# A change to a kernel

A Trainium2 kernel in raw Bass for eight cores. Each change is traced through the code before it is run; then its result is given, and at the end why.

## The inputs

The reference program's inputs, by name, type and shape, before any split over the cores:

~~~text
x: float32 [2, 512, 128]
cond_1024: float32 [2, 128]
L0_cond_w_q: float32 [128, 128]
L0_cond_b_q: float32 [128]
L0_cond_w_k: float32 [128, 128]
L0_cond_b_k: float32 [128]
L0_cond_w_v: float32 [128, 128]
L0_cond_b_v: float32 [128]
L0_cond_w_o: float32 [128, 128]
L0_cond_b_o: float32 [128]
L0_cond_w_f1: float32 [128, 512]
L0_cond_b_f1: float32 [512]
L0_cond_w_f2: float32 [512, 128]
L0_cond_b_f2: float32 [128]
L0_cond_w_ada: float32 [128, 768]
L0_cond_b_ada: float32 [768]
L0_ffn_wqkv: float32 [2, 128, 1536]
L0_ffn_q_scale: float32 [2, 64]
L0_ffn_k_scale: float32 [2, 64]
L0_ffn_wo: float32 [2, 512, 128]
L0_ffn_ln_g: float32 [2, 128]
L0_ffn_ln_b: float32 [2, 128]
L0_ffn_w1: float32 [2, 128, 682]
L0_ffn_b1: float32 [2, 682]
L0_ffn_w2: float32 [2, 341, 128]
L0_ffn_b2: float32 [2, 128]
~~~

## The kernel

This version passes the check below. Parts that the changes do not touch are left out, as marked.

~~~python
import math
from contextlib import ExitStack
import concourse.bass as bass
from concourse import mybir
F32 = mybir.dt.float32
F16 = mybir.dt.float16
BF16 = mybir.dt.bfloat16
I32 = mybir.dt.int32
ALU = mybir.AluOpType
ACT = mybir.ActivationFunctionType
AXX = mybir.AxisListType.X
P = 128
# ... lines 13 to 17 left out
EPS = 1e-7
MAX_TANH = 0.99998998641967773438
MAX_ARTANH = 0.5 * math.log((1 + MAX_TANH) / (1 - MAX_TANH))
EXP_SCALE_BITS = 12
# ... lines 22 to 24 left out
SMALL_NORM = 1 / 32
SMALL_RATIO = math.atanh(SMALL_NORM) / SMALL_NORM
# ... lines 27 to 32 left out
FF_CHUNKS = FF // P
# ... lines 34 to 36 left out
PACKS = {
# ... lines 38 to 40 left out
    "post": (("w_o", DIM), ("b_o", DIM), ("w_f1", FF), ("b_f1", FF_CHUNKS), ("w_f2", FF_CHUNKS * DIM), ("b_f2", DIM)),
# ... lines 42 to 45 left out
def adaln_ffn_kernel(nc, x, ada_pack, eye_pack, pre_pack, post_pack, local_pack, layer_pack, out):
    S, D = x.shape
    T = S // P
    TQ = LOCAL_TILES
    SQ = TQ * P
    H, HD, G = HEADS, D // HEADS, GROUPS
    FC = FF_CHUNKS
# ... lines 53 to 59 left out
    UNITS = [(g, 0, SQ) for g in range(G - 1)] + [(G - 1, t * P, P) for t in range(TQ)]
    NU = len(UNITS)
    NS = NU * T
    with ExitStack() as ctx:
        def sb(name, shape, dt=F32):
            return ctx.enter_context(nc.sbuf_tensor(name, shape, dt))
        bank = ctx.enter_context(nc.psum_tensor("bank", [P, 8, 512], F32))
        def bk(i, n=512, at=0):
            return bank[:, i, at:at + n]
# ... lines 69 to 83 left out
        w_f1, b_f1, b_f2 = parts["w_f1"], parts["b_f1"], parts["b_f2"]
        w_f2 = parts["w_f2"].rearrange("p (c n) -> p c n", c=FC)
# ... lines 86 to 113 left out
        x_in = sb("x_in", [P, T, D])
        cond_rep = sb("cond_rep", [P, P])
        ada_col = sb("ada_col", [P, 2])
        ada_row = sb("ada_row", [P, 4, D])
        bn6 = sb("bn6", [P, T, 12])
        mean_var = sb("mean_var", [P, T, 2])
        sml = sb("sml", [P, 32, T])
# ... lines 121 to 123 left out
        xn = sb("xn", [P, T, D])
# ... lines 125 to 137 left out
        q_pad = sb("q_pad", [P, G, 4, SQ], F16)
        probs = carve(in_attention, "r i n", r=3, i=2, n=512)
        o_raw = sb("o_raw", [P, 2, SQ])
        den_r = sb("den_r", [P, TQ, 4])
        o_tok = sb("o_tok", [P, TQ, H, HD])
        o_T = sb("o_T", [P, SQ])
        a_sb = sb("a_sb", [P, TQ, D])
        w_sb = sb("w_sb", [P, TQ, D])
        junk = sb("junk", [P, 8, D], BF16)
        junk_act = sb("junk_act", [P, 4, D], BF16)
        x_mid = sb("x_mid", [P, TQ, D])
        z_T = sb("z_T", [P, FC, SQ])
        z_sq = sb("z_sq", [P, FC, SQ])
        x_layer = sb("x_layer", [P, DEPTH + 1, TQ, D])
        x_between = sb("x_between", [P, DEPTH, TQ, D])
        hs_T = sb("hs_T", [P, SQ])
        rope_l = [[sb(f"rope_{n}{l}", [P, 2, m]) for n, m in (("q", QN), ("k", SQ))] for l in range(DEPTH)]
        q_terms = carve(in_layers, "r i t", r=PAIRS, i=2, t=QN)
        k_terms = carve(in_layers, "r i t", r=PAIRS, i=2, t=SQ)
        q_sq = carve(in_layers, "r t", r=PAIRS, t=QN)
        k_sq = carve(in_layers, "r t", r=PAIRS, t=SQ)
        k_rot = carve(in_layers, "r t", r=PAIRS, t=SQ)
# ... lines 160 to 164 left out
        k_loc = sb("k_loc", [P, PAIRS, SQ])
# ... lines 166 to 172 left out
        gate_T = sb("gate_T", [P, NH, SQ])
        names = """warm_s x_in_s ada_in eye_in pre_in post_in local_in layer_in_0 layer_in_1 out_s eyes zero_s
        cond_rep_s ada_mm ada_s dve_step ln_num ln_den xn_s xT_mm hT_s hsq_s hn_mm square_s root_s power_s lvar_s lstd_s cut_s ucut_s u_pool qkv_mm u_s usq_s head_s v_s kq_f_s high_s split_s late_split_s
        qT_mm kT_mm qT_act qT_dve kT_act kT_dve scores_mm probs_s pv_mm oraw_s oturn_mm otok_s oT_mm oT_s wo_mm asq_s gated_s tanh_in tanh_s a_s
        h2_s h2T_mm h2T_s z_mm z_s zsq_s zn_mm z2_mm x_s rope_s
# ... lines 178 to 185 left out
        WO, H2T, Z, ZN, Z2 = 7, 4, (0, 1, 2, 3), (6, 7), (4, 5)
# ... lines 187 to 203 left out
        def _(sp):
            sp.dma_start(x_in[:, :, :], x.rearrange("(t p) d -> p t d", p=P)).then_inc(q["x_in_s"], 16)
# ... lines 206 to 217 left out
        def _(pool):
# ... lines 219 to 235 left out
            few_roots(sml[:, 4, 0:T], sml[:, 1, 0:T], 0.5)
# ... lines 237 to 242 left out
            few_roots(sml[:, 4, 0:T], sml[:, 1, 0:T], -0.5)
            pool.wait_ge(q["square_s"], 3)
            few_roots(sml[:, 7, 0:T], sml[:, 6, 0:T], -0.5)
# ... lines 246 to 258 left out
            pool_v.tensor_tensor(ks[:, :, 1:4:2, :], twice(k_f[:, T // 2:]), ks[:, :, 0:3:2, :], ALU.subtract).then_inc(q["late_split_s"], 1)
# ... lines 260 to 266 left out
            few_roots(sml[:, 16:18, 0:TQ], sml[:, 14:16, 0:TQ], -0.5)
            pool.wait_ge(q["square_s"], 5)
            few_roots(sml[:, 4, 0:TQ], sml[:, 1, 0:TQ], 0.5)
            pool.wait_ge(q["square_s"], 6)
            few_roots(sml[:, 4, 0:TQ], sml[:, 1, 0:TQ], -0.5)
            for step in (7, 8):
                pool.wait_ge(q["square_s"], step)
                few_roots(sml[:, 7, 0:TQ], sml[:, 6, 0:TQ], -0.5)
            pool.wait_ge(q["square_s"], 9)
            few_roots(sml[:, 16:18, 0:TQ], sml[:, 14:16, 0:TQ], -0.5)
            for l in range(DEPTH):
# ... lines 278 to 288 left out
                for t in range(TQ):
                    pool.wait_ge(q["lvar_s"], l * TQ + t + 1)
                    pool_v.tensor_tensor(sml[:, 5, t:t + 1], sml[:, 1, t:t + 1], powers[-0.5], ALU.pow).then_inc(q["lstd_s"], 1)
        @block.tensor
        def _(pe):
# ... lines 294 to 307 left out
            for t in range(T):
                pe.wait_ge(q["xn_s"], t + 1)
                tr(bank[:, XT[t // 2], t % 2 * P:(t % 2 + 1) * P], xn[:, t, :], eye_f).then_inc(q["xT_mm"], 1)
# ... lines 311 to 323 left out
            for step, n in ((1, 6), (TQ, 21)):
                pe.wait_ge(q["u_s"], step)
# ... lines 326 to 374 left out
            def heads_T(t):
                pe.wait_ge(q["otok_s"], NU - TQ + t + 1)
                tr(bk(HEADS_T, P, t * P), o_tok[:, t, :, :].rearrange("p h d -> p (h d)"), eye_f).then_inc(q["oT_mm"], 1)
            def project(t):
                pe.wait_ge(q["oT_s"], t + 1)
                mm(bk(WO, P, t * P), o_T[:, t * P:(t + 1) * P], w_o, start=False, stop=True, skip_group_check=True).then_inc(q["wo_mm"], 1)
            for n in range(NS + 4):
                if n < NS:
                    scores(n)
                if n == 1:
                    pe.wait_ge(q["post_in"], 16)
                    for t in range(TQ):
                        mm(bk(WO, P, t * P), eye_f, b_o, start=(t == 0), stop=False, skip_group_check=True)
                    stay_awake(TURN, 2)
                if n > T and n % T == 3:
                    turn(n // T - 1)
                if n == NS + 1:
                    heads_T(0)
                if 2 <= n < NS + 2:
                    weigh(n - 2)
            project(0)
            heads_T(1)
            project(1)
            stay_awake(IDLE, 14)
            pe.wait_ge(q["tanh_in"], 1)
            stay_awake(IDLE, 24)
            pe.wait_ge(q["ln_num"], 2)
            stay_awake(IDLE, 24)
            for t in range(TQ):
                pe.wait_ge(q["h2_s"], t + 1)
                last = tr(bank[:, H2T, t * P:(t + 1) * P], xn[:, t, :], eye_f)
            last.then_inc(q["h2T_mm"], 1)
            pe.wait_ge(q["h2T_s"], 1)
            for c in range(FC):
                mm(bk(Z[c], SQ), w_f1[:, c * P:(c + 1) * P], hT[:, 0:SQ], start=True, stop=True).then_inc(q["z_mm"], 1)
            def z_out(c):
                pe.wait_ge(q["z_s"], c + 1)
                for t in range(TQ):
                    last = mm(bk(Z2[t], D), z_T[:, c, t * P:(t + 1) * P], w_f2[:, c, :], start=(c == 0), stop=(c == FC - 1))
                return last
            def z_norm(c):
                pe.wait_ge(q["zsq_s"], c + 1)
# ... lines 417 to 426 stand in the diff
            pe.wait_ge(q["a_s"], TQ)
            stay_awake(Z[0], 14)
            pe.wait_ge(q["tanh_in"], 2)
            stay_awake(Z[0], 8)
            def tokens_T(l, t):
                pe.wait_ge(q["x_s"], l * TQ + t + 1)
                x_l = x_layer[:, l]
                mm(bk(L_HS[t], P)[0:64], x_l[:, t, 0:64], eye_f, start=True, stop=True, skip_group_check=True)
                last = mm(bk(L_HS[t], P)[64:P], x_l[:, t, 64:D], shift[:, t, :], start=True, stop=(t == 0), skip_group_check=True)
                if t:
                    last = mm(bk(L_HS[t], P)[64:P], x_l[:, t - 1, 64:D], shift[:, 2, :], start=False, stop=True, skip_group_check=True)
                last.then_inc(q["lT_mm"], 1)
            def keys(l, r):
                if r == 0:
                    pe.wait_ge(q[f"layer_in_{l}"], 16)
                    pe.wait_ge(q["lT_act"], l + 1)
                    pe.wait_ge(q["lT_dve"], l + 1)
                for i, w in enumerate((wqkv, wqk_half)):
                    last = mm(bk(L_K[r], SQ, i * SQ), w[l][:, INNER + r * P:INNER + (r + 1) * P], hs_T[:, :], start=True, stop=True)
                last.then_inc(q["lk_mm"], 1)
            def queries(l, r):
                for i, w in enumerate((wqkv, wqk_half)):
                    last = mm(bk(L_Q[r], QN, i * QN), w[l][:, r * P:(r + 1) * P], hs_T[:, WIN:SQ], start=True, stop=True)
                last.then_inc(q["lq_mm"], 1)
            def values(l, t):
                pe.wait_ge(q["lkterms_s"], l * PAIRS + L_K.index(L_V[t]) + 1)
                mm(bk(L_V[t]), hs_T[:, t * P:(t + 1) * P], wqkv[l][:, 2 * INNER:], start=True, stop=True).then_inc(q["lv_mm"], 1)
            def key_norms(l):
                pe.wait_ge(q["lkterms_s"], l * PAIRS + L_K.index(L_KN) + 1)
                for r in range(PAIRS):
                    pe.wait_ge(q["lksq_s"], l * PAIRS + r + 1)
                    for c in range(SQ // WIN):
                        last = mm(bank[32 * c:32 * c + 32, L_KN, 0:WIN], gather[:, r, :], k_sq[:, r, c * WIN:(c + 1) * WIN],
                                  start=(r == 0), stop=(r == PAIRS - 1), skip_group_check=True)
                last.then_inc(q["lkn_mm"], 1)
            def query_norms(l):
                for r in range(PAIRS):
                    pe.wait_ge(q["lqsq_s"], l * PAIRS + r + 1)
                    for c in range(P // 32):
                        at = min(c, NW - 1) * WIN
                        last = mm(bank[32 * c:32 * c + 32, L_KN, WIN:2 * WIN], gather[:, r, :], q_sq[:, r, at:at + WIN],
                                  start=(r == 0), stop=(r == PAIRS - 1), skip_group_check=True)
                last.then_inc(q["lqn_mm"], 1)
            def key_scales(l):
                pe.wait_ge(q["lqterms_s"], (l + 1) * PAIRS)
                pe.wait_ge(q["lqkinv_s"], l + 1)
                for r in range(PAIRS):
                    for c in range(SQ // WIN):
                        rows = slice(32 * c, 32 * c + 32)
                        last = mm(bk(L_KB[c], WIN, r * WIN), spread[rows, r, :], qk_inv[rows, 0:WIN], start=True, stop=True, skip_group_check=True)
# ... lines 477 to 489 left out
            def window_scores(l, j):
                pe.wait_ge(q["lqrot_s"], (l + 1) * PAIRS)
                pe.wait_ge(q["lkeys_s"], l * SQ // WIN + j + 2)
# ... lines 493 to 530 left out
            def shifted(l, t):
# ... lines 532 to 537 left out
            def norm_T(l, t):
                pe.wait_ge(q["lhn_s"], l * TQ + t + 1)
                tr(bk(F_HT[t], P), xn[:, t, :], eye_f).then_inc(q["lhT_mm"], 1)
# ... lines 541 to 545 left out
            def down(l, t):
                for c, (c0, cn) in enumerate(HC):
                    pe.wait_ge(q["lff_s"], (l * TQ + t) * NH + c + 1)
                    last = mm(bk(F_OUT[t], D, SQ), gate_T[0:cn, c, t * P:(t + 1) * P], w2[l][0:cn, c, :], start=(c == 0), stop=(c == NH - 1))
                last.then_inc(q["lf2_mm"], 1)
            pe.wait_ge(q["local_in"], 16)
            for l in range(DEPTH):
# ... lines 553 to 580 left out
                shifted(l, 0)
                tile_out(l, 1)
                stay_awake(F_GATE[0], 2)
                shifted(l, 1)
# ... lines 585 to 594 left out
        def _(act):
            ac = nc.scalar.activation
            def logs(step, n):
                act.wait_ge(q["ln_num"], step)
                ac(sml[:, 2, 0:n], sml[:, 0, 0:n], ACT.Ln, bias=ones_col[:, 0:1], scale=1.0)
                ac(sml[:, 3, 0:n], sml[:, 0, 0:n], ACT.Ln, bias=ones_col[:, 0:1], scale=-1.0).then_inc(q["ln_den"], 1)
            def tanh(step):
                act.wait_ge(q["tanh_in"], step)
                ac(sml[:, 9, 0:TQ], sml[:, 8, 0:TQ], ACT.Tanh).then_inc(q["tanh_s"], 1)
# ... lines 604 to 607 left out
            for half in (1, 0):
                if half == 0:
                    act.wait_ge(q["hT_s"], 1)
                ac(hT_sq[:, half * S // 2:(half + 1) * S // 2], bk(XT[half], S // 2), ACT.Square,
                   scale=ada_col[:, 1:2], bias=ada_col[:, 0:1]).then_inc(q["hsq_s"], 1)
            act.wait_ge(q["cut_s"], 1)
            for t in range(TQ, T):
                act.wait_ge(q["qkv_mm"], t + 1)
                ac(u_kv[:, t, :, :, :].rearrange("p i h d -> p (i h d)"), bk(QKV[t], 2 * D), ACT.Copy, scale=sml[:, 7, t:t + 1]).then_inc(q["ucut_s"], 1)
            for t in range(T):
                if t < TQ:
                    act.wait_ge(q["u_s"], t + 1)
                else:
                    act.wait_ge(q["u_pool"], t - TQ + 1)
                if t < TQ:
                    ac(u_sq[:, t, 2 * D:], u_q[:, t, :, :].rearrange("p h d -> p (h d)"), ACT.Square)
                ac(u_sq[:, t, 0:2 * D], u_kv[:, t, :, :, :].rearrange("p i h d -> p (i h d)"), ACT.Square).then_inc(q["usq_s"], 1)
            nc.scalar.preload_act_table(ACT.Exp)
            act.wait_ge(q["kq_f_s"], 1)
            ac(four(q_split)[:, :, 0:2, :], twice(q_f), ACT.Copy).then_inc(q["high_s"], 1)
            for half in range(T // 2):
                ts_ = slice(2 * half, 2 * half + 2)
                act.wait_ge(q["kq_f_s"], 2 + half)
                ac(four(k_split[:, ts_])[:, :, 0:3:2, :], twice(k_f[:, ts_]), ACT.Copy).then_inc(q["high_s"], 1)
            act.wait_ge(q["zero_s"], 1)
            for t, j in Q_ACT:
                act.wait_ge(q["qT_mm"], t + 1)
                rows = slice(32 * j, 32 * j + 32)
                last = ac(q_pad[rows, :, j, t * P:(t + 1) * P], turned_f16(QT[t])[rows], ACT.Copy)
            last.then_inc(q["qT_act"], 1)
            act.wait_ge(q["kT_mm"], 1)
            ac(k_T[:, :, 0:P], turned_f16(KT[0]), ACT.Copy).then_inc(q["kT_act"], 1)
            for n in range(NS):
                act.wait_ge(q["scores_mm"], n + 1)
                if n >= 3:
                    act.wait_ge(q["pv_mm"], n - 2)
                width = 2 * UNITS[n // T][2]
                ac(probs[:, n % 3, :, 0:width], bank[:, 2 * (n % 2):2 * (n % 2) + 2, 0:width], ACT.Exp,
                   scale=2.0 ** (-2 * EXP_SCALE_BITS) / math.sqrt(HD)).then_inc(q["probs_s"], 1)
            act.wait_ge(q["gated_s"], TQ)
            for t in range(TQ):
                last = ac(junk_act[:, t, :], bank[:, WO, t * P:(t + 1) * P], ACT.Square, accum_out=sml[:, 10, t:t + 1])
            last.then_inc(q["asq_s"], 1)
            tanh(1)
            logs(2, TQ)
# ... lines 653 to 660 stand in the diff
            last.then_inc(q["asq_s"], 1)
            tanh(2)
            def key_squares(l, r):
                act.wait_ge(q["lk_mm"], l * PAIRS + r + 1)
                ac(k_sq[:, r, :], bk(L_K[r], SQ), ACT.Square).then_inc(q["lksq_s"], 1)
            def query_squares(l, r):
                act.wait_ge(q["lq_mm"], l * PAIRS + r + 1)
                ac(q_sq[:, r, :], bk(L_Q[r], QN), ACT.Square).then_inc(q["lqsq_s"], 1)
            def values(l, t):
                act.wait_ge(q["lv_mm"], l * TQ + t + 1)
                ac(v_loc[:, 2 * t, :, 0:LD], bk(L_V[t]).rearrange("p (h d) -> p h d", d=LD), ACT.Copy).then_inc(q["lv_s"], 1)
            def window_exp(l, j):
                act.wait_ge(q["lqinv_s"], l + 1)
                act.wait_ge(q["lmax_s"], l * NW + j + 1)
                to = p_loc[:, j, :, :].rearrange("p r (k c) -> p r k c", k=2)
                if j % 2 == 1:
                    to = to[:, :, ::-1, :]
                S4 = bk(W_S[j]).rearrange("p (r k c) -> p r k c", r=PAIRS, k=2)
                for r in range(PAIRS):
                    ac(to[:, r], S4[:, r], ACT.Exp, bias=less_logit[:, j, r:r + 1],
                       scale=q_inv[:, j * PAIRS + r:j * PAIRS + r + 1]).then_inc(q["lp_s"], 1)
            def window_probs_T(l, j):
                act.wait_ge(q["lpT_mm"], l * NW + j + 1)
                ac(pT_loc[:, j, :, :].rearrange("p r c -> p (r c)"), bk(W_PT[j]), ACT.Copy).then_inc(q["lpT_act"], 1)
            def window_out_T(l, j):
                act.wait_ge(q["loT_mm"], l * NW + j + 1)
                w = j + 1
                ac(oT_loc[:, w // 2, :, :, (w % 2) * WIN:(w % 2 + 1) * WIN],
                   bk(W_OT[j], 2 * P).rearrange("p (r a c) -> p r a c", r=2, a=2), ACT.Copy).then_inc(q["loT_s"], 1)
            def norm_T(l, t):
                act.wait_ge(q["lhT_mm"], l * TQ + t + 1)
                ac(hT[:, t * P:(t + 1) * P], bk(F_HT[t], P), ACT.Identity, scale=ln[l][:, 0:1], bias=ln[l][:, 1:2]).then_inc(q["lhT_act"], 1)
            def gate(l, t):
                act.wait_ge(q["lg_mm"], l * TQ + t + 1)
                for c, (c0, cn) in enumerate(HC):
                    ac(gate_T[0:cn, c, t * P:(t + 1) * P], bank[0:cn, F_GATE[t], c * P:(c + 1) * P], ACT.Gelu,
                       bias=b1[l][0:cn, 1, c:c + 1]).then_inc(q["lgate_s"], 1)
            act.wait_ge(q["zero_s"], 5)
            for l in range(DEPTH):
                act.wait_ge(q["lT_mm"], l * TQ + 1)
                ac(hs_T[:, 0:P], bk(L_HS[0], P), ACT.Copy).then_inc(q["lT_act"], 1)
                for r in range(PAIRS):
# ... lines 703 to 720 left out
        def _(dve):
            v = nc.vector
            chain = [0]
            def mark(ins):
                chain[0] += 1
                ins.then_inc(q["dve_step"], 1)
                return chain[0]
            def after(step):
                dve.wait_ge(q["dve_step"], step)
            def link(ins):
                after(mark(ins))
            def tt(o, a, b, op):
                link(v.tensor_tensor(o, a, b, op))
            def ts(o, a, s1, op0, s2=None, op1=ALU.bypass):
                link(v.tensor_scalar(o, a, s1, s2, op0, op1))
            def stt(o, a, sc, b, op0, op1):
                link(v.scalar_tensor_tensor(o, a, sc, b, op0, op1))
            def rsqrt_parts(y, a, meanwhile=()):
                n = math.prod(a.shape[1:])
                like = a.shape[1:]
                f, u, w = (root[:, i, 0:n] if len(like) == 1 else root[:, i, 0:n].rearrange("p (k t) -> p k t", k=like[0]) for i in range(3))
                ts(y.bitcast(I32), a.bitcast(I32), -0.5, ALU.mult, float(RSQRT_MAGIC), ALU.add)
                if n == TQ:
                    for t in range(TQ):
                        last = v.scalar_tensor_tensor(f[:, t:t + 1], y[:, t:t + 1], y[:, t:t + 1], a[:, t:t + 1], ALU.mult, ALU.mult)
                    link(last)
                else:
                    tt(f, y, y, ALU.mult)
                    tt(f, f, a, ALU.mult)
                for step in meanwhile:
                    step()
                v.scalar_tensor_tensor(u, f, RSQRT_A1, f, ALU.add, ALU.mult)
                stt(w, f, RSQRT_A2, f, ALU.add, ALU.mult)
                return u, w
            def rsqrt(y, a, meanwhile=()):
                u, w = rsqrt_parts(y, a, meanwhile)
                stt(u, u, RSQRT_B1, y, ALU.add, ALU.mult)
                stt(y, w, RSQRT_B2, u, ALU.add, ALU.mult)
            squares = [0]
            def squares_out(ins):
                squares[0] += 1
                ins.then_inc(q["square_s"], 1)
            def roots_in():
                dve.wait_ge(q["root_s"], squares[0])
            def cut(y, signal=None):
                roots_in()
                if signal:
                    v.tensor_scalar(y, y, MAX_ARTANH, 1.0, ALU.mult, ALU.min).then_inc(q[signal], 1)
                    dve.wait_ge(q[signal], 1)
                else:
                    ts(y, y, MAX_ARTANH, ALU.mult, 1.0, ALU.min)
            def moments(src, n, written=None):
                steps = []
                for t in range(n):
                    if written:
                        after(written[t])
                    steps.append(mark(v.bn_stats(bn6[:, t, 0:6], src[:, t, :])))
                for t in range(n):
# ... lines 779 to 810 stand in the diff
            v.memset(ones_col[:, :], 1.0)
            dve.wait_ge(q["x_in_s"], 16)
            moments_at = moments(x_in, T)
            def adaln_columns():
# ... lines 815 to 821 stand in the diff
            dve.wait_ge(q["ada_s"], 1)
            for half in range(2):
                dve.wait_ge(q["xT_mm"], (half + 1) * T // 2)
                if half:
                    dve.wait_ge(q["hsq_s"], 1)
                v.tensor_scalar(hT[:, half * S // 2:(half + 1) * S // 2], bk(XT[half], S // 2), ada_col[:, 1:2], ada_col[:, 0:1],
                                ALU.mult, ALU.add).then_inc(q["hT_s"], 1)
            dve.wait_ge(q["ada_mm"], 2)
            dve.wait_ge(q["pre_in"], 16)
            tt(ada_row[:, :, :].rearrange("p k d -> p (k d)"), bk(ROW), parts["b_row"], ALU.add)
            v.tensor_scalar(ada_row[:, 2, :], ada_row[:, 2, :], 1.0, None, ALU.add)
            dve.wait_ge(q["hn_mm"], 1)
            squares_out(v.tensor_scalar(sml[:, 6, :], bk(NORMS, T, 16), EPS * EPS, None, ALU.max))
            cut(sml[:, 7, :], "cut_s")
            norms = lambda a: a[:, 0:n_heads]
            kv2 = norm2[:, 0:2 * T * H].rearrange("p (t i h) -> p t i h", t=T, i=2)
            q2 = norm2[:, 2 * T * H:n_heads].rearrange("p (t h) -> p t h", t=TQ)
            def head_squares(t):
                dve.wait_ge(q["usq_s"], t + 1)
                last = v.tensor_reduce(kv2[:, t, :, :].rearrange("p i h -> p (i h)"), u_sq[:, t, 0:2 * D].rearrange("p (h d) -> p h d", d=HD), AXX, ALU.add)
                if t < TQ:
                    last = v.tensor_reduce(q2[:, t, :], u_sq[:, t, 2 * D:].rearrange("p (h d) -> p h d", d=HD), AXX, ALU.add)
                return last
            for t in range(TQ):
                dve.wait_ge(q["qkv_mm"], t + 1)
                f = sml[:, 7, t:t + 1]
                if t < TQ:
                    v.scalar_tensor_tensor(u_q[:, t, :, :].rearrange("p h d -> p (h d)"), bk(QKV[t], D, 2 * D), f, b_kvq[:, 2 * D:], ALU.mult, ALU.add)
                v.scalar_tensor_tensor(u_kv[:, t, :, :, :].rearrange("p i h d -> p (i h d)"), bk(QKV[t], 2 * D), f, b_kvq[:, 0:2 * D],
                                       ALU.mult, ALU.add).then_inc(q["u_s"], 1)
            for t in range(T):
                last = head_squares(t)
            link(last)
            link(v.tensor_reduce(norm2[:, n_heads:], norm2[:, 0:n_heads].rearrange("p (i h) -> p i h", h=H), AXX, ALU.add))
            ts(norm2[:, :], norm2[:, :], EPS * EPS, ALU.max)
            rsqrt(factor[:, :], norm2[:, :])
            ts(factor[:, n_heads:], factor[:, n_heads:], RATIO * MAX_ARTANH, ALU.mult, RATIO, ALU.min)
            hf = factor[:, 0:n_heads].rearrange("p (i h) -> p i h", h=H)
            v.scalar_tensor_tensor(hf, hf, MAX_ARTANH, factor[:, n_heads:].unsqueeze(2).to_broadcast([P, n_all, H]),
                                   ALU.mult, ALU.min).then_inc(q["head_s"], 1)
            dve.wait_ge(q["head_s"], 1)
            kv_f = factor[:, 0:2 * T * H].rearrange("p (t i h) -> p t i h", t=T, i=2)
            q_ff = factor[:, 2 * T * H:n_heads].rearrange("p (t h) -> p t h", t=TQ)
            v.scalar_tensor_tensor(q_f[:, :, :, :].rearrange("p t h d -> p (t h) d"), u_q[:, :, :, :].rearrange("p t h d -> p (t h) d"),
                                   2.0 ** EXP_SCALE_BITS, q_ff.rearrange("p t h -> p (t h)").unsqueeze(2).to_broadcast([P, TQ * H, HD]),
                                   ALU.mult, ALU.mult).then_inc(q["kq_f_s"], 1)
            for half in range(T // 2):
                for t in (2 * half, 2 * half + 1):
                    last = v.scalar_tensor_tensor(k_f[:, t, :, :], u_kv[:, t, 0, :, :], 2.0 ** EXP_SCALE_BITS,
                                                  kv_f[:, t, 0, :].unsqueeze(2).to_broadcast([P, H, HD]), ALU.mult, ALU.mult)
                last.then_inc(q["kq_f_s"], 1)
            dve.wait_ge(q["high_s"], 1)
            qs = four(q_split)
            v.tensor_tensor(qs[:, :, 2:4, :], twice(q_f), qs[:, :, 0:2, :], ALU.subtract).then_inc(q["split_s"], 1)
            dve.wait_ge(q["high_s"], 2)
            ks = four(k_split[:, 0:2])
            v.tensor_tensor(ks[:, :, 1:4:2, :], twice(k_f[:, 0:2]), ks[:, :, 0:3:2, :], ALU.subtract).then_inc(q["split_s"], 1)
            dve.wait_ge(q["zero_s"], 1)
            def turned_queries(t):
                dve.wait_ge(q["qT_mm"], t + 1)
                for j in range(4):
                    if (t, j) not in Q_ACT:
                        rows = slice(32 * j, 32 * j + 32)
                        last = v.tensor_copy(q_pad[rows, :, j, t * P:(t + 1) * P], turned_f16(QT[t])[rows])
                last.then_inc(q["qT_dve"], 1)
            for t in range(TQ):
                turned_queries(t)
# ... lines 889 to 894 stand in the diff
                dve.wait_ge(q["oT_mm"], t + 1)
                v.tensor_copy(o_T[:, t * P:(t + 1) * P], bk(HEADS_T, P, t * P)).then_inc(q["oT_s"], 1)
            for u, (g, first, width) in enumerate(UNITS):
                if u == NU - 1:
                    heads_T(0)
                dve.wait_ge(q["pv_mm"], (u + 1) * T)
                if u >= 2:
                    dve.wait_ge(q["oturn_mm"], u - 1)
                v.tensor_copy(o_raw[:, u % 2, 0:width], bk(4 + u % 2, width)).then_inc(q["oraw_s"], 1)
                dve.wait_ge(q["oturn_mm"], u + 1)
                tiles = slice(first // P, (first + width) // P)
                results = bk(TURN, width).rearrange("p (t j e) -> p t j e", j=4, e=32)
                over = den_r[:, tiles, :]
                link(v.reciprocal(over, results[:, :, :, HD]))
                v.tensor_tensor(o_tok[:, tiles, 4 * g:4 * g + 4, :], results[:, :, :, 0:HD],
                                over.unsqueeze(3).to_broadcast([P, width // P, 4, HD]), ALU.mult).then_inc(q["otok_s"], 1)
            heads_T(1)
            def mobius_step(a, i_gate, x_old, x_new, step, signal=None):
                r = lambda k: sml[:, k, 0:TQ]
                for t in range(TQ):
                    if step == 2:
                        dve.wait_ge(q["a_s"], t + 1)
                    v.tensor_tensor(w_sb[:, t, :], a[:, t, :], ada_row[:, i_gate, :], ALU.mult).then_inc(q["gated_s"], 1)
                for t in range(TQ):
                    dve.wait_ge(q["gated_s"], (step - 1) * TQ + t + 1)
                    for i, (k, b) in enumerate(((11, w_sb[:, t, :]), (12, x_old[:, t, :]))):
                        last = v.tensor_tensor_reduce(out=junk[:, 2 * t + i, :], in0=w_sb[:, t, :], in1=b, scale=1.0, scalar=0.0,
                                                      op0=ALU.mult, op1=ALU.add, accum_out=sml[:, k, t:t + 1])
                link(last)
                dve.wait_ge(q["asq_s"], step)
                two = lambda k: sml[:, k:k + 2, 0:TQ]
                col = lambda k, t: sml[:, k, t:t + 1]
                squares_out(v.tensor_scalar(two(14), two(10), EPS * EPS, None, ALU.max))
                v.tensor_scalar(r(19), r(13), -1.0, 1.0, ALU.mult, ALU.add)
                roots_in()
                v.tensor_scalar(r(20), r(16), MAX_ARTANH, 1.0, ALU.mult, ALU.min)
                tt(r(21), r(15), r(17), ALU.mult)
                v.tensor_tensor(r(8), r(20), r(21), ALU.mult).then_inc(q["tanh_in"], 1)
                v.scalar_tensor_tensor(r(12), r(12), 2.0, r(17), ALU.mult, ALU.mult)
# ... lines 934 to 978 stand in the diff
            for c in range(FC):
                dve.wait_ge(q["z_mm"], c + 1)
                v.tensor_scalar(z_T[:, c, :], bk(Z[c], SQ), b_f1[:, c:c + 1], None, ALU.add).then_inc(q["z_s"], 1)
            dve.wait_ge(q["zn_mm"], 1)
            squares_out(v.tensor_scalar(sml[:, 6, 0:TQ], bank[:, ZN[0]:ZN[-1] + 1, 0], EPS * EPS, None, ALU.max))
            cut(sml[:, 7, 0:TQ])
            dve.wait_ge(q["z2_mm"], 1)
            for t in range(TQ):
                v.scalar_tensor_tensor(a_sb[:, t, :], bk(Z2[t], D), sml[:, 7, t:t + 1], b_f2, ALU.mult, ALU.add).then_inc(q["a_s"], 1)
            mobius_step(a_sb[:, :, :], 3, x_mid, x_layer[:, 0], 2, "x_s")
            step_of = [0] * TQ
            def done(t, ins):
                step_of[t] = mark(ins)
            def ready(t):
                after(step_of[t])
            scratch = lambda t, i, n: root[:, i, WIN * t:WIN * t + n]
            def guess(t, y, a):
                ready(t)
                done(t, v.tensor_scalar(y.bitcast(I32), a.bitcast(I32), -0.5, float(RSQRT_MAGIC), ALU.mult, ALU.add))
            def quadratics(t, n):
                ready(t)
                f, u, w = (scratch(t, i, n) for i in range(3))
                v.scalar_tensor_tensor(u, f, RSQRT_A1, f, ALU.add, ALU.mult)
                done(t, v.scalar_tensor_tensor(w, f, RSQRT_A2, f, ALU.add, ALU.mult))
            def first_quadratic(t, y, n):
                ready(t)
                u = scratch(t, 1, n)
                done(t, v.scalar_tensor_tensor(u, u, RSQRT_B1, y, ALU.add, ALU.mult))
            def second_quadratic(t, y, n):
                ready(t)
                done(t, v.scalar_tensor_tensor(y, scratch(t, 2, n), RSQRT_B2, scratch(t, 1, n), ALU.add, ALU.mult))
            def second_tokens(l):
                dve.wait_ge(q["lT_mm"], (l + 1) * TQ)
                v.tensor_copy(hs_T[:, P:SQ], bk(L_HS[1], P)).then_inc(q["lT_dve"], 1)
            def key_terms(l, r):
                dve.wait_ge(q["lksq_s"], l * PAIRS + r + 1)
                v.tensor_tensor(k_terms[:, r, :, :], bk(L_K[r]).rearrange("p (i t) -> p i t", i=2), rope_l[l][1][:, :, :],
                                ALU.mult).then_inc(q["lkterms_s"], 1)
            def query_terms(l, r):
                dve.wait_ge(q["lqsq_s"], l * PAIRS + r + 1)
                v.tensor_tensor(q_terms[:, r, :, :], bk(L_Q[r], 2 * QN).rearrange("p (i t) -> p i t", i=2), rope_l[l][0][:, :, :],
# ... lines 1020 to 1047 left out
            def window_max(l, j):
                dve.wait_ge(q["ls_mm"], l * NW + j + 1)
                S4 = bk(W_S[j]).rearrange("p (r c) -> p r c", r=PAIRS)
                link(v.tensor_reduce(less_max[:, j, :], S4, AXX, ALU.max, negate=True))
# ... lines 1052 to 1056 left out
            def window_normalise(l, j):
                dve.wait_ge(q["lpv_mm"], l * NW + j + 1)
                O4 = bk(W_PV[j], PAIRS * (LD + 1)).rearrange("p (r d) -> p r d", r=PAIRS)
                link(v.reciprocal(o_den[:, j, :], O4[:, :, LD]))
                v.tensor_tensor(o_loc[:, j, :, :], O4[:, :, 0:LD], o_den[:, j, :].unsqueeze(2).to_broadcast([P, PAIRS, LD]),
                                ALU.mult).then_inc(q["lo_s"], 1)
            col = lambda k, t: sml[:, k, t:t + 1]
# ... lines 1064 to 1066 left out
            def early_features(l, t):
                dve.wait_ge(q["lx1_s"], l * TQ + t + 1)
                v.bn_stats(bn6[:, t, 0:6], x_between[:, l, t, 0:64])
                v.tensor_copy(xn[:, t, 0:64], x_between[:, l, t, 0:64])
# ... lines 1071 to 1073 left out
            def moments_of(t):
                ready(t)
                done(t, v.bn_aggr(mean_var[:, t, :], bn6[:, t, :]))
                v.tensor_copy(xn[:, t, 64:D], bk(F_UP[t], 64))
            def variance(t):
                ready(t)
                v.tensor_scalar(col(1, t), mean_var[:, t, 1:2], 1e-5, None, ALU.add).then_inc(q["lvar_s"], 1)
            def centre_and_scale(l, t):
                dve.wait_ge(q["lstd_s"], l * TQ + t + 1)
                v.tensor_scalar(xn[:, t, :], xn[:, t, :], mean_var[:, t, 0:1], col(5, t), ALU.subtract, ALU.mult).then_inc(q["lhn_s"], 1)
            def residual(l, t):
                to = x_layer[:, l + 1, t, :]
                done(t, v.tensor_tensor(to, x_between[:, l, t, :], b2[l], ALU.add))
                if l == DEPTH - 1:
                    ready(t)
                    done(t, v.tensor_tensor(to, to, x_in[:, t, :], ALU.add))
# ... lines 1090 to 1096 left out
            def add_feed_forward(l, t):
# ... lines 1098 to 1100 left out
                v.tensor_tensor(to, to, bk(F_OUT[t], D, SQ), ALU.add).then_inc(q["x_s"], 1)
            dve.wait_ge(q["rope_s"], 4 * DEPTH)
            for l in range(DEPTH):
# ... lines 1104 to 1109 left out
                for c in range(SQ // WIN):
# ... lines 1111 to 1133 left out
                v.tensor_scalar(hT[:, P:SQ], bk(F_HT[1], P), ln[l][:, 0:1], ln[l][:, 1:2], ALU.mult, ALU.add).then_inc(q["lhT_dve"], 1)
# ... lines 1135 to 1181 left out
def kernel(**inputs):
# ... lines 1183 to 1188 left out
    B, S, D = x.shape
    n_local = LOCAL_TILES * P
    rows = lambda b: np.broadcast_to(b.reshape(1, -1), (P, b.size))
    cond, ffn = (lambda n: a["L0_cond_" + n]), (lambda n: a["L0_ffn_" + n])
    eye = np.eye(P, dtype=np.float32)
    shared = {
        "eye": _pack("eye", {"eye": eye}),
        "pre": _pack("pre", {
            "w_kvq": np.concatenate([cond("w_k"), cond("w_v"), cond("w_q")], 1),
            "b_kvq": rows(np.concatenate([cond("b_k"), cond("b_v"), cond("b_q")])),
            "b_row": rows(cond("b_ada").reshape(6, D)[2:6])}),
        "post": _pack("post", {
            "w_o": cond("w_o"), "b_o": rows(cond("b_o")), "w_f1": cond("w_f1"), "b_f1": cond("b_f1").reshape(-1, P).T,
            "w_f2": cond("w_f2").reshape(-1, P, D).transpose(1, 0, 2), "b_f2": rows(cond("b_f2"))}),
# ... lines 1203 to 1207 left out
    for l in range(DEPTH):
# ... lines 1209 to 1212 left out
        layers.append(_pack("layer", {"wqkv": ffn("wqkv")[l], "wqk_half": half_turned(ffn("wqkv")[l][:, :2 * INNER]), "wo": wo, "w1": ffn("w1")[l], "w2": w2, "b1": b1,
                                      "ln": np.stack([ffn("ln_g")[l], ffn("ln_b")[l]], 1), "b2": rows(ffn("b2")[l])}))
# ... lines 1215 to 1220 left out
    for b in range(B):
        for c in range(CORES_PER_BATCH):
# ... lines 1223 to 1225 left out
            maps.append({
# ... lines 1227 to 1231 left out
            own.append(n)
    nc = _bacc.Bacc("TRN2", target_bir_lowering=False, num_devices=1)
    args = [nc.dram_tensor(f"in_{n}", maps[0][n].shape, _mybir.dt.from_np(maps[0][n].dtype), kind="ExternalInput").ap()
            for n in ("x", "ada", "eye", "pre", "post", "local", "layer")]
    args.append(nc.dram_tensor("out_0", (n_local, D), _mybir.dt.float32, kind="ExternalOutput").ap())
# ... lines 1237 to 1240 left out
~~~

## The check

Each version is built for the chip and then run in the instruction-level simulator with its race detector on. The run must end, and the outputs must be finite and agree with the reference within bounds. A version can fail by a data race, a semaphore race, a deadlock, NaN or inf, wrong values, a read of memory that it has not written, or a refusal by the build. The simulator fills memory that was never written with NaN and refuses most reads of bytes that still belong to an earlier tile.

## Change 1, to the kernel above

~~~diff
--- before.py
+++ after.py
@@ -417,10 +417,12 @@
                 for t in range(TQ):
                     last = mm(bk(ZN[t], 1), z_sq[:, c, t * P:(t + 1) * P], ones_col[:, :], start=(c == 0), stop=(c == FC - 1))
                 return last
+            for c in range(2):
+                z_out(c)
             for c in range(FC):
                 last = z_norm(c)
             last.then_inc(q["zn_mm"], 1)
-            for c in range(FC):
+            for c in range(2, FC):
                 last = z_out(c)
             last.then_inc(q["z2_mm"], 1)
             stay_awake(Z[0], 8)
@@ -653,8 +655,8 @@
             act.wait_ge(q["h2T_mm"], 1)
             ac(hT[:, 0:SQ], bk(H2T, SQ), ACT.Copy).then_inc(q["h2T_s"], 1)
             for c in range(FC):
-                act.wait_ge(q["z_s"], c + 1)
-                ac(z_sq[:, c, :], z_T[:, c, :], ACT.Square).then_inc(q["zsq_s"], 1)
+                act.wait_ge(q["z_mm"], c + 1)
+                ac(z_sq[:, c, :], bk(Z[c], SQ), ACT.Square, bias=b_f1[:, c:c + 1]).then_inc(q["zsq_s"], 1)
             act.wait_ge(q["a_s"], TQ)
             for t in range(TQ):
                 last = ac(junk_act[:, 2 + t, :], a_sb[:, t, :], ACT.Square, accum_out=sml[:, 10, t:t + 1])
@@ -779,32 +781,30 @@
                     after(steps[t])
                     steps[t] = mark(v.bn_aggr(mean_var[:, t, :], bn6[:, t, 0:6]))
                 return steps
-            def inverse_std(n, step, moments_at, meanwhile=None):
+            def artanh_of_length(n, step, meanwhile=()):
                 r = lambda k: sml[:, k, 0:n]
                 K = 2 * SMALL_RATIO
-                for t in range(n):
-                    after(moments_at[t])
-                    m = mean_var[:, t, 0:1]
-                    last = v.scalar_tensor_tensor(sml[:, 0, t:t + 1], m, m, mean_var[:, t, 1:2], ALU.mult, ALU.add)
-                link(last)
-                squares_out(v.tensor_scalar(r(1), r(0), float(D), SMALL_NORM ** 2, ALU.mult, ALU.max))
-                v.tensor_scalar(r(13), r(0), float(D), None, ALU.mult)
-                ts(r(6), r(0), float(D), ALU.mult, SMALL_NORM ** 2, ALU.min)
+                squares_out(v.tensor_scalar(r(1), r(13), SMALL_NORM ** 2, None, ALU.max))
+                ts(r(6), r(13), SMALL_NORM ** 2, ALU.min)
                 stt(r(6), r(6), 3.75, r(6), ALU.add, ALU.mult)
                 ts(r(6), r(6), -4 / 45 * K, ALU.mult, K, ALU.add)
+                for pass_ in meanwhile:
+                    pass_()
                 roots_in()
                 v.tensor_scalar(r(0), r(4), MAX_TANH, None, ALU.min).then_inc(q["ln_num"], 1)
                 dve.wait_ge(q["ln_num"], step)
                 tt(r(6), r(6), r(0), ALU.mult)
                 stt(r(6), r(6), 1e-6, r(6), ALU.mult, ALU.mult)
-                if meanwhile:
-                    meanwhile()
+            def inverse_std(n, step, meanwhile=()):
+                r = lambda k: sml[:, k, 0:n]
                 dve.wait_ge(q["ln_den"], step)
                 tt(r(5), r(2), r(3), ALU.subtract)
                 tt(r(4), r(5), r(5), ALU.mult)
                 for t in range(n):
                     last = v.tensor_scalar(sml[:, 1, t:t + 1], sml[:, 4, t:t + 1], mean_var[:, t, 1:2], sml[:, 6, t:t + 1], ALU.mult, ALU.add)
                 squares_out(last)
+                for pass_ in meanwhile:
+                    pass_()
                 roots_in()
                 tt(r(4), r(4), r(5), ALU.mult)
             v.memset(warm[:, :], 1.0).then_inc(q["warm_s"], 1)
@@ -815,7 +815,14 @@
                 dve.wait_ge(q["ada_mm"], 1)
                 tt(ada_col[:, :], bk(ADA, 2), parts["b_ada"][:, 0:2], ALU.add)
                 v.tensor_scalar(ada_col[:, 1:2], ada_col[:, 1:2], 1.0, None, ALU.add).then_inc(q["ada_s"], 1)
-            inverse_std(T, 1, moments_at)
+            for t in range(T):
+                after(moments_at[t])
+                m = mean_var[:, t, 0:1]
+                last = v.scalar_tensor_tensor(sml[:, 0, t:t + 1], m, m, mean_var[:, t, 1:2], ALU.mult, ALU.add)
+            link(last)
+            ts(sml[:, 13, :], sml[:, 0, :], float(D), ALU.mult)
+            artanh_of_length(T, 1)
+            inverse_std(T, 1)
             for t in range(T):
                 v.tensor_scalar(xn[:, t, :], x_in[:, t, :], mean_var[:, t, 0:1], sml[:, 4, t:t + 1], ALU.subtract, ALU.mult).then_inc(q["xn_s"], 1)
             adaln_columns()
@@ -889,6 +896,8 @@
             for t in range(1, T):
                 dve.wait_ge(q["kT_mm"], t + 1)
                 v.tensor_copy(k_T[:, :, t * P:(t + 1) * P], turned_f16(KT[t])).then_inc(q["kT_dve"], 1)
+            v.tensor_tensor_reduce(out=junk[:, 0, :], in0=ada_row[:, 1, :], in1=ada_row[:, 1, :], scale=1.0, scalar=0.0,
+                                   op0=ALU.mult, op1=ALU.add, accum_out=sml[:, 24, 0:1])
             dve.wait_ge(q["local_in"], 16)
             v.tensor_copy(mask_b[:, :, :].rearrange("p w c -> p (w c)"), masks).then_inc(q["eyes"], 1)
             def heads_T(t):
@@ -934,45 +943,69 @@
                 tt(r(19), r(19), r(17), ALU.mult)
                 dve.wait_ge(q["tanh_s"], step)
                 v.tensor_tensor(r(11), r(9), r(9), ALU.mult)
-                of_w = mark(v.tensor_tensor(r(15), r(19), r(9), ALU.mult))
-                dots = [mark(v.tensor_scalar(col(16, t), col(9, t), col(12, t), 1.0, ALU.mult, ALU.add)) for t in range(TQ)]
+                v.tensor_tensor(r(16), r(9), r(12), ALU.mult)
+                tt(r(15), r(19), r(9), ALU.mult)
+                v.tensor_scalar(r(14), r(16), 1.0, None, ALU.add)
+                v.tensor_tensor(r(20), r(11), r(13), ALU.add)
+                tt(r(18), r(11), r(13), ALU.mult)
+                v.tensor_tensor(r(18), r(18), r(14), ALU.add)
+                v.tensor_tensor(r(20), r(20), r(16), ALU.add)
+                tt(r(14), r(14), r(11), ALU.add)
+                def term(t):
+                    return mark(v.tensor_scalar(w_sb[:, t, :], w_sb[:, t, :], col(15, t), None, ALU.mult))
+                def add(t):
+                    after(terms[t])
+                    return mark(v.scalar_tensor_tensor(w_sb[:, t, :], x_old[:, t, :], col(14, t), w_sb[:, t, :], ALU.mult, ALU.add))
+                def divide(t):
+                    after(sums[t])
+                    last = v.tensor_scalar(x_new[:, t, :], w_sb[:, t, :], col(21, t), None, ALU.mult)
+                    return last.then_inc(q[signal], 1) if signal else mark(last)
+                terms, sums = [], []
+                floored = mark(v.tensor_scalar(r(21), r(18), EPS, None, ALU.max))
+                times = mark(v.tensor_tensor(r(18), r(20), r(18), ALU.mult))
+                terms.append(term(0))
+                after(floored)
+                over = mark(v.reciprocal(r(21), r(21)))
+                terms.append(term(1))
+                if step == 1:
+                    after(over)
+                    tt(r(18), r(18), r(21), ALU.mult)
+                    sums.append(add(0))
+                    link(v.tensor_tensor(r(13), r(18), r(21), ALU.mult))
+                    sums.append(add(1))
+                    rows = []
+                    artanh_of_length(TQ, 2, [lambda: rows.extend(divide(t) for t in range(TQ)),
+                                             lambda: rows.extend(moments(x_new, TQ, rows[:]))])
+                    return rows[TQ:]
                 for t in range(TQ):
-                    after(dots[t])
-                    under = mark(v.scalar_tensor_tensor(col(18, t), col(11, t), col(13, t), col(16, t), ALU.mult, ALU.add))
-                v.tensor_tensor(r(14), r(16), r(11), ALU.add)
-                after(of_w)
-                terms = [mark(v.tensor_scalar(w_sb[:, t, :], w_sb[:, t, :], col(15, t), None, ALU.mult)) for t in range(TQ)]
-                after(under)
-                ts(r(18), r(18), EPS, ALU.max)
-                v.reciprocal(r(20), r(18))
-                sums = []
+                    sums.append(add(t))
+                after(over)
                 for t in range(TQ):
-                    after(terms[t])
-                    sums.append(mark(v.scalar_tensor_tensor(w_sb[:, t, :], x_old[:, t, :], col(14, t), w_sb[:, t, :], ALU.mult, ALU.add)))
-                steps = []
+                    divide(t)
+            dve.wait_ge(q["wo_mm"], TQ)
+            moments_at = mobius_step(bk(WO, SQ).rearrange("p (t d) -> p t d", d=D), 0, x_in, x_mid, 1)
+            centred = []
+            for t in range(TQ):
+                after(moments_at[t])
+                centred.append(mark(v.scalar_tensor_tensor(xn[:, t, :], x_mid[:, t, :], mean_var[:, t, 0:1], ada_row[:, 2, :], ALU.subtract, ALU.mult)))
+            def parts_of_length():
                 for t in range(TQ):
-                    after(sums[t])
-                    last = v.tensor_scalar(x_new[:, t, :], w_sb[:, t, :], col(20, t), None, ALU.mult)
-                    if signal:
-                        last.then_inc(q[signal], 1)
-                    else:
-                        steps.append(mark(last))
-                return steps
-            dve.wait_ge(q["wo_mm"], TQ)
-            x_mid_at = mobius_step(bk(WO, SQ).rearrange("p (t d) -> p t d", d=D), 0, x_in, x_mid, 1)
-            moments_at = moments(x_mid, TQ, x_mid_at)
-            def centre():
-                for t in range(TQ):
-                    v.scalar_tensor_tensor(xn[:, t, :], x_mid[:, t, :], mean_var[:, t, 0:1], ada_row[:, 2, :], ALU.subtract, ALU.mult)
-            inverse_std(TQ, 2, moments_at, centre)
+                    after(centred[t])
+                    for k, b, scale in ((22, xn[:, t, :], 1.0), (23, ada_row[:, 1, :], 2.0)):
+                        last = v.tensor_tensor_reduce(out=junk[:, 4 + 2 * t + (k - 22), :], in0=xn[:, t, :], in1=b, scale=scale, scalar=0.0,
+                                                      op0=ALU.mult, op1=ALU.add, accum_out=sml[:, k, t:t + 1])
+                link(last)
+            inverse_std(TQ, 2, [parts_of_length])
+            for t in range(TQ):
+                last = v.tensor_scalar(sml[:, 6, t:t + 1], sml[:, 22, t:t + 1], sml[:, 4, t:t + 1], sml[:, 23, t:t + 1], ALU.mult, ALU.add)
+            link(last)
+            for t in range(TQ):
+                last = v.tensor_scalar(sml[:, 6, t:t + 1], sml[:, 6, t:t + 1], sml[:, 4, t:t + 1], sml[:, 24, 0:1], ALU.mult, ALU.add)
+            link(last)
+            squares_out(v.tensor_scalar(sml[:, 6, 0:TQ], sml[:, 6, 0:TQ], EPS * EPS, None, ALU.max))
             shifted = [mark(v.scalar_tensor_tensor(xn[:, t, :], xn[:, t, :], sml[:, 4, t:t + 1], ada_row[:, 1, :], ALU.mult, ALU.add))
                        for t in range(TQ)]
-            for t in range(TQ):
-                after(shifted[t])
-                last = v.tensor_tensor_reduce(out=junk[:, 4 + t, :], in0=xn[:, t, :], in1=xn[:, t, :], scale=1.0, scalar=0.0,
-                                              op0=ALU.mult, op1=ALU.add, accum_out=sml[:, 6, t:t + 1])
-            link(last)
-            squares_out(v.tensor_scalar(sml[:, 6, 0:TQ], sml[:, 6, 0:TQ], EPS * EPS, None, ALU.max))
+            after(shifted[-1])
             cut(sml[:, 7, 0:TQ])
             for t in range(TQ):
                 v.tensor_scalar(xn[:, t, :], xn[:, t, :], sml[:, 7, t:t + 1], None, ALU.mult).then_inc(q["h2_s"], 1)
~~~

### Trace

1. The hunks in order.
 - PE: `z_out(0)` and `z_out(1)` move ahead of `z_norm`. This touches banks Z2 = (4, 5) and ZN = (6, 7), with waits `z_s` and `zsq_s`.
 - ACT: the squares read `bk(Z[c], SQ)` with bias `b_f1[:, c:c + 1]` after `z_mm`. They used to read `z_T` after `z_s`.
 - DVE: `inverse_std` is split into `artanh_of_length` and `inverse_std`, on `sml` rows 0 to 6 and 13.
 - DVE start: row 13 is formed once and both halves are called for T.
 - DVE: a new `tensor_tensor_reduce` writes `junk[:, 0]` and `sml[:, 24, 0:1]`.
 - DVE: the tail of `mobius_step` is rewritten on rows 11 to 21, `w_sb` and `x_new`. The norm of the shifted row is now built from rows 22, 23, 24, with `junk` 4 to 7.

2. PE order. `z_out(0)` waits `z_s` >= 1 and writes bank 4 for t = 0 and bank 5 for t = 1, with start at c = 0. Could bank 4 still hold H2T data being read? PE passed `pe.wait_ge(q["h2T_s"], 1)` before the Z matmuls, and that increment sits on ACT's copy out of H2T. The Z2 groups stay open while `z_norm` writes banks 6 and 7. A `first_mm` clears only its own bank's bits (the Trainium skill, "PSUM — Partial Sum Buffer"), so the open sums in 4 and 5 survive. The later loop runs c = 2, 3, with stop at c = 3, and `z2_mm` is raised once. There is no fault here.

3. Could the new PE order block? `z_out(0)` needs `z_s`, DVE raises `z_s` from `z_mm`, and PE issues all four Z matmuls before any `z_out`. `zsq_s` now depends on `z_mm` alone. The waits form no cycle.

4. ACT operands. The bias is a [P, 1] fp32 SBUF column and the input is fp32 PSUM, both legal for an ACTIVATE. Is `b_f1` loaded? PE waits `post_in` >= 16 at n == 1, and ACT's `h2T_mm` wait comes after that on PE, so the bytes have landed. The value (z + b)^2 equals the square of `z_T`.

5. Who reads bank Z[c], and when?
 - ACT: `act.wait_ge(q["z_mm"], c + 1)`, then a read of `bk(Z[c], SQ)`.
 - DVE: `dve.wait_ge(q["z_mm"], c + 1)`, then `v.tensor_scalar(z_T[:, c, :], bk(Z[c], SQ), ...)`.
 
 For c = 0 both wait for 1 and both read bank 0, all 128 partitions, 256 columns. At c = 1 both wait for 2 and read bank 1. At c = 3 both wait for 4 and read bank 3. The old line `act.wait_ge(q["z_s"], c + 1)` put ACT behind DVE's increment for the same c, and ACT then read SBUF. The diff removes that wait and puts in its place one on `z_mm`, which does not put ACT behind DVE.

6. Does another semaphore separate the two reads? After `h2T_s` ACT has only these squares to do. DVE's last work before the loop is the `h2_s` scaling, which precedes `h2T_mm`. Both engines are therefore idle when the first `z_mm` arrives. Neither loop waits on the other: DVE's next wait involving ACT's squares is `zn_mm`, after all four chunks. The two reads of bank 0 start almost together. For later chunks one engine may drift ahead, but nothing enforces it.

7. Is read against read a conflict? The same page says that ScalarE and VectorE accessing one bank and quadrant at once raise `PSUM_COLLISION`, that reads against reads are included, and that colliding reads mostly return wrong data. The printed kernel keeps such reads apart elsewhere:
 - On XT, ACT takes half 1 while DVE takes half 0, and they swap through `hT_s` and `hsq_s`.
 - `key_terms` waits `lksq_s`, which ACT raises after its own read of L_K.
 - On WO, ACT waits `gated_s` before its squares.
 - On QT the two engines take different 32-row groups.
 
 Step 5 is the one printed place where the same bank and quadrants are open to both engines with no wait between them.

8. `artanh_of_length(T, 1)`. `ts(sml[:, 13, :], ...)` is linked, so row 13 is complete before rows 1 and 6 read it. `squares_out` counts run 1 and 2 for T, 3 for the norms, 4 for the first Möbius step, 5 and 6 for TQ, 7 for the h2 norm, 8 for zn and 9 for the second Möbius step. That matches the pool's waits on 3, 5, 6, 7, 8, 9. Row 4 is rewritten by DVE only after `roots_in`.

9. Möbius rows.
 - Rows 11 and 16 are finished by the link on row 15.
 - Rows 14, 20 and the first row 18 are finished by the link on row 18; the final row 18 and row 20 by the link on row 14.
 - `floored` writes row 21, which the reciprocal awaits.
 - `times` rewrites row 18 in place, and `after(over)` covers that write for the next reader.
 - Row 13 becomes (r11 + r13 + r16) times the denominator over the floored denominator squared, which is the squared length of the new point. It is linked before `artanh_of_length(TQ, 2)` reads it, and it serves step 2 as the old length.
 - `rows` holds two divide marks and then two aggregate marks, so `rows[TQ:]` has two entries.

10. The norm from parts. With centred row c, scale s and shift b, the length is (|c|²s + 2c·b)s + |b|². Rows 22, 23 and 24 hold those three sums. `link(last)` closes rows 22 and 23, and row 24 precedes many linked steps. `junk` indices are 4, 5 for t = 0 and 6, 7 for t = 1, inside 8. `sml` has 32 rows. `shifted` rewrites `xn` only after those reads were linked, and `after(shifted[-1])` precedes the last scaling. Whether omitted lines use rows 22 to 24 cannot be seen.

11. Reuse of Z[0] by `stay_awake(Z[0], 8)`: PE passed `zsq_s` >= 4 and `z_s` >= 4, so both readers are finished.

12. Weighing. The rewritten DVE arithmetic and its marks hold, as do the PE reorder and the pool's counts. The one fault met is the unordered pair of reads of banks 0 to 3 by ACT and DVE, released by the same `z_mm` value, with an overlap that is nearly certain at c = 0. The remaining doubt is whether the checker counts two reads as a conflict. The forecast is a PSUM bank conflict between ScalarE and VectorE on Z[c].

Verdict before the run: it fails with a data race (chance of passing: 21 in 100).

### Result

The version failed with a data race.

~~~text
PsumBankConflict: PSUM bank conflict (core 0): Activation READ(bank) and the earlier DVE READ(bank) both use PSUM bank 0, partitions 0-31, and nothing orders them: the earlier instruction is DVE instruction #171 and engine Activation is only synchronized with DVE instructions through #170.
Prior Instruction I-1646 : DVE TensorScalarPtr wait:S[z_mm]>=1 out=[dt.float32@z_T_set:[[1024, 128], [1, 256]]] in=[dt.float32@bank_set:[[4096, 128], [1, 256]], dt.float32@pack_post_set+768:[[1412, 128], [1, 1]]] op0=AluOpType.add reverse0=False op1=AluOpType.bypass reverse1=False apply_transpose=False is_tensor_scalar_addr=False is_scalar_tensor_tensor=False is_tensor_tensor_scan=False negate_second_output=False  update:S[z_s]++1
Current Instruction I-1223 : ACT Activation wait:S[z_mm]>=1 out=[dt.float32@z_sq_set:[[1024, 128], [1, 256]]] in=[dt.float32@bank_set:[[4096, 128], [1, 256]], dt.float32@pack_post_set+768:[[1412, 128], [1, 1]], 1, 0] func=ActivationFunctionType.Square  update:S[zsq_s]++1
  F
~~~

## Trying a fix

Step 5 found it: I-1223 (ACT) and I-1646 (DVE) both wait only for `z_mm` >= 1 before reading bank 0, and Activation knows DVE through #170, not #171. Waiting for `z_s` supplies the order for each `c`, leaving PE's early `z_out` operands undelayed.

~~~diff
--- before.py
+++ after.py
@@ -656,5 +656,5 @@
             ac(hT[:, 0:SQ], bk(H2T, SQ), ACT.Copy).then_inc(q["h2T_s"], 1)
             for c in range(FC):
-                act.wait_ge(q["z_mm"], c + 1)
+                act.wait_ge(q["z_s"], c + 1)
                 ac(z_sq[:, c, :], bk(Z[c], SQ), ACT.Square, bias=b_f1[:, c:c + 1]).then_inc(q["zsq_s"], 1)
             act.wait_ge(q["a_s"], TQ)
~~~

Each `z_s` increment comes from DVE's completed read of `bk(Z[c], SQ)`, which itself waited for `z_mm`, so ACT's read follows both the matmul and DVE. DVE may then be on the next chunk, which is another bank. The squares still come from PSUM with the bias. No count changes and no cycle forms, since DVE waits for no square inside its loop. The second Möbius step may hide another fault, but its printed links look complete. Chance of passing: 90 in 100.

The patched version passed the check.

The run confirms that no conflict remains on banks 0 to 3 in the simulator; the patched version was not run on a chip. The patch cures the fault and keeps the PSUM source, the bias and the earlier `z_out`. It gives up the release of the squares by `z_mm`, and so the overlap of ACT's and DVE's reads of one chunk. No other printed place needs the same mend.

## Why change 1 failed

The rule is in "PSUM — Partial Sum Buffer" of the Trainium skill: two engines must not access one bank × quadrant at once, reads against reads included. Before the change the wait on `z_s` ordered the squares, and their source `z_T` kept ACT out of these banks.

A chip would be harmed when the reads overlap, which is likely at c = 0 (this kernel: not run on a chip).

The trace in hindsight. The forecast before the first run was right. Steps 5 and 6 decided it and hold: one `z_mm` value releases both readers, and no other semaphore parts them. The run named only c = 0; c = 1 to 3 had the same shape. Step 7's "the one printed place" rests partly on bank assignments that are left out, such as those of QT and the layers; the passing run reported no such conflict there. Step 12's doubt whether two reads count is settled: they do. Step 10's doubt about rows 22 to 24 is eased, since the patched version keeps those lines and passed. It also keeps the code of steps 2, 4 and 8 to 10.

To carry over. When a change moves an engine's read from an SBUF copy back to the PSUM bank it was copied from, check that a wait still separates that read from the copying engine's read of the same bank and quadrant, because ScalarE and VectorE reads collide too.
